# A change to a kernel

A Trainium2 kernel in raw Bass. Each change is traced through the code before it is run; then its result is given, and at the end why.

## The reference

~~~python
import numpy as np
import jax
import jax.numpy as jnp
def _softmax(x, axis=-1):
    return jax.nn.softmax(x, axis=axis)
def _gelu(x):
    return jax.nn.gelu(x, approximate=True)
def _silu(x):
    return jax.nn.silu(x)
def _sigmoid(x):
    return jax.nn.sigmoid(x)
def _layernorm(x, axis=-1, eps=1e-05):
    m = jnp.mean(x, axis=axis, keepdims=True)
    v = jnp.var(x, axis=axis, keepdims=True)
    return (x - m) / jnp.sqrt(v + eps)
def _scatter_add(tgt, idx, src, axis=0):
    return tgt.at[idx].add(src)
def _segment_sum(src, seg, n):
    return jax.ops.segment_sum(src, seg, n)
kernel_name = 'mk_adj_preln_d1_adj_r2_b4b1c4'
def setup_inputs(seed: int=0):
    np.random.seed(seed)
    _w = jnp.asarray
    def _rec_inputs():
        import jax
        import jax.numpy as jnp
        _gk = jax.random.key(seed)
        x = 7.22e-05 + 1 * jax.random.normal(jax.random.fold_in(_gk, 1), (8, 2048, 128), jnp.float32)
        _a = jax.random.bernoulli(jax.random.fold_in(_gk, 2), 0.00390625, (2048, 2048))
        _a = jnp.logical_or(_a, jnp.swapaxes(_a, -1, -2))
        _a = jnp.logical_or(_a, jnp.eye(2048, dtype=bool))
        _af = _a.astype(jnp.float32)
        _af = _af * jax.random.uniform(jax.random.fold_in(_gk, 3), (2048, 2048), jnp.float32, 0.05, 0.119748)
        adj = _af
        return (x, adj)
    x, adj = _rec_inputs()
    def _L0_gnn_setup():
        import jax, jax.numpy as jnp
        import numpy as np
        B, N, F_IN, F_OUT = (8, 2048, 128, 128)
        key = jax.random.key(seed)
        k1, k2, k3 = jax.random.split(key, 3)
        H = jax.random.normal(k1, (B, N, F_IN), dtype=jnp.float32)
        W = jax.random.normal(k2, (F_IN, F_OUT), dtype=jnp.float32) * (1.0 / np.sqrt(F_IN))
        A = jax.random.normal(k3, (N, N), dtype=jnp.float32) * (1.414 * np.sqrt(2.0 / (N + N)))
        return {'H': H, 'W': W, 'A': A}
    _L0_gnn_all = _L0_gnn_setup()
    _L0_gnn_in = {k: v for k, v in _L0_gnn_all.items() if k in ('W',)}
    del _L0_gnn_all
    return {'x': x, 'adj': adj, 'L0_gnn_W': _L0_gnn_in['W']}
def reference(x, adj, L0_gnn_W):
    import jax
    import jax.numpy as jnp
    def _L0_gnn_ref(H, W, A):
        import jax, jax.numpy as jnp
        import numpy as np
        B, N, F_IN, F_OUT = (8, 2048, 128, 128)
        HW = jnp.einsum('bnf,fo->bno', H, W)
        A_norm = jax.nn.relu((A + A.T) * 0.5)
        D = jnp.sum(A_norm, axis=1)
        D_safe = jnp.where(D > 0, D, 1.0)
        d_inv_sqrt = jnp.where(D > 0, D_safe ** (-0.5), 0.0)
        DAD = d_inv_sqrt[:, None] * A_norm * d_inv_sqrt[None, :]
        L_norm = jnp.eye(N, dtype=H.dtype) - DAD
        out = jnp.einsum('nm,bmo->bno', L_norm, HW)
        return jax.nn.relu(out)
    h = jnp.maximum(_layernorm(x, axis=-1), 0.0)
    x = x + _L0_gnn_ref(h, L0_gnn_W, adj)
    return x
_drawn_inputs = setup_inputs
def setup_inputs(seed=0):
    import zlib
    import numpy as np
    out = dict(_drawn_inputs(seed))
    spreads = {}
    factors = {}
    for name, (base, spread) in spreads.items():
        noise = np.random.default_rng([zlib.crc32(name.encode()), seed]).standard_normal(out[name].shape)
        drawn = base * np.exp(spread * noise) if base else spread * noise
        out[name] = jnp.asarray(drawn.astype(out[name].dtype))
    for name, factor in factors.items():
        out[name] = (out[name] * factor).astype(out[name].dtype)
    return out
~~~

## The kernel

This version passes the check below.

~~~python
from contextlib import ExitStack
import concourse.bass as bass
from concourse import mybir
ALU = mybir.AluOpType
ACT = mybir.ActivationFunctionType
F32 = mybir.dt.float32
F16 = mybir.dt.float16
P = 128
LN_EPS = 1e-5
LO_UP = 2048.0
G_UP = 512.0
def gnn_kernel(nc: bass.Bass, x: bass.AP, adj: bass.AP, W: bass.AP, out: bass.AP):
    B, N, F = x.shape
    NB = N // P
    CW = 512
    BPC = CW // P
    NCH = N // CW
    SLOTS = 3
    HALF = NB // 2
    assert F == P and B % 2 == 0 and NB % BPC == 0
    row_at, col_at, at = [], [], 0
    for s in range(SLOTS):
        row_at.append(at)
        at += (NB - s) * P
        col_at.append(at)
        at += (NB - 1 - s) * P
    STAGE = at
    def blocks_of(first):
        return [(j, min(BPC, NB - j)) for j in range(first, NB, BPC)]
    t_before = [sum(len(blocks_of(s)) for s in range(k)) for k in range(NB + 1)]
    f_before = [sum(len(blocks_of(s + 1)) for s in range(k)) for k in range(NB + 1)]
    with ExitStack() as ctx:
        def sb(name, shape, dt):
            return ctx.enter_context(nc.sbuf_tensor(name, shape, dt))
        def psum(name, shape, dt):
            return ctx.enter_context(nc.psum_tensor(name, shape, dt))
        def sem(name):
            return ctx.enter_context(nc.semaphore(name))
        mat = sb("mat", [P, NB, 2, N], F16)
        stage = sb("stage", [P, STAGE], F32)
        xln = sb("xln", [P, SLOTS, 2, F], F32)
        g = sb("g", [P, 2, NB, 3, F], F16)
        norm2 = sb("norm2", [P, 2, F], F32)
        w_sb = sb("w_sb", [F, F], F32)
        ident = sb("ident", [P, P], F32)
        ident16 = sb("ident16", [P, P], F16)
        ones_hi = sb("ones_hi", [P, 1], F16)
        ones_lo = sb("ones_lo", [P, 1], F16)
        minus_half = sb("minus_half", [P, NB], F32)
        rowacc = sb("rowacc", [P, NB], F32)
        deg = sb("deg", [P, NB], F32)
        stats2 = sb("stats2", [P, NB, 2, 6], F32)
        mv2 = sb("mv2", [P, NB, 2, 2], F32)
        pre3 = sb("pre3", [P, NB, 3], F32)
        inv3 = sb("inv3", [P, NB, 3], F32)
        gain2 = sb("gain2", [P, NB, 2], F32)
        y_in = sb("y_in", [P, NB], F32)
        y_out = sb("y_out", [P, NB], F32)
        stats = sb("stats", [P, NB, 6], F32)
        mv = sb("mv", [P, NB, 2], F32)
        veps = sb("veps", [P, NB], F32)
        rstd = sb("rstd", [P, NB], F32)
        gain = sb("gain", [P, NB], F32)
        xs = stage[:, 0:2 * NB * F].rearrange("p (b t f) -> p b t f", b=2, t=NB)
        at = 2 * NB * F
        norm = stage[:, at:at + NB * F].rearrange("p (t f) -> p t f", t=NB)
        at += NB * F
        u_sb = stage[:, at:at + 2 * CW].rearrange("p (s n) -> p s n", s=2)
        at += 2 * CW
        o_sb = stage[:, at:at + 2 * CW].rearrange("p (s t f) -> p s t f", s=2, f=F)
        acc = psum("acc", [P, NCH, CW], F32)
        tp = psum("tp", [P, 2, CW], F32)
        ft = psum("ft", [P, BPC, 2, P], F16)
        dps = psum("dps", [P, CW], F32)
        ident_zero = sem("ident_zero")
        ident_done = sem("ident_done")
        ident16_done = sem("ident16_done")
        consts_done = sem("consts_done")
        w_here = sem("w_here")
        row_here = [sem(f"row_here{s}") for s in range(SLOTS)]
        col_here = [sem(f"col_here{s}") for s in range(SLOTS)]
        xln_here = [sem(f"xln_here{s}") for s in range(SLOTS)]
        adjT_ready = sem("adjT_ready")
        sum_done = sem("sum_done")
        relu_done = sem("relu_done")
        hi_done = sem("hi_done")
        lo_done = sem("lo_done")
        colsum_done = sem("colsum_done")
        deg_done = sem("deg_done")
        stats2_done = sem("stats2_done")
        mv2_done = sem("mv2_done")
        pre3_done = sem("pre3_done")
        inv3_done = sem("inv3_done")
        gain2_done = sem("gain2_done")
        norm2_done = sem("norm2_done")
        ghi2_done = sem("ghi2_done")
        glo2_done = sem("glo2_done")
        gneg2_done = sem("gneg2_done")
        diag_done = sem("diag_done")
        diag_hi_done = sem("diag_hi_done")
        shell_done = sem("shell_done")
        matT_ready = sem("matT_ready")
        matT_stored = sem("matT_stored")
        y_done = sem("y_done")
        x_here = [sem(f"x_here{s}") for s in range(2)]
        acc_ready = sem("acc_ready")
        u_ready = sem("u_ready")
        uw_ready = sem("uw_ready")
        relu_out_done = sem("relu_out_done")
        add_done = sem("add_done")
        stored = [sem(f"stored{s}") for s in range(2)]
        stats_done = sem("stats_done")
        mv_done = sem("mv_done")
        veps_done = sem("veps_done")
        rstd_done = sem("rstd_done")
        gain_done = sem("gain_done")
        norm_done = sem("norm_done")
        ghi_done = sem("ghi_done")
        glo_done = sem("glo_done")
        gneg_done = sem("gneg_done")
        x_blocks = x.rearrange("b (t p) f -> b p t f", p=P)
        out_blocks = out.rearrange("b (t p) f -> b p t f", p=P)
        def row_part(k, j, n):
            o = row_at[k % SLOTS] + (j - k) * P
            return stage[:, o:o + n * P]
        def col_part(k, j):
            o = col_at[k % SLOTS] + (j - k - 1) * P
            return stage[:, o:o + P]
        block = ctx.enter_context(nc.Block())
        @block.sync
        def _(sp):
            def load_shell(k):
                slot = k % SLOTS
                if k >= SLOTS:
                    sp.wait_ge(shell_done, k - SLOTS + 1)
                sp.dma_start(row_part(k, k, NB - k), adj[k * P:(k + 1) * P, k * P:N]).then_inc(row_here[slot], 16)
                if k + 1 < NB:
                    dst = stage[:, col_at[slot]:col_at[slot] + (NB - 1 - k) * P]
                    sp.dma_start(dst.rearrange("p (j c) -> p j c", c=P),
                                 adj[(k + 1) * P:N, k * P:(k + 1) * P].rearrange("(j p) c -> p j c", p=P)
                                 ).then_inc(col_here[slot], 16)
                sp.dma_start(xln[:, slot], x[0:2, k * P:(k + 1) * P, :].rearrange("b p f -> p b f")
                             ).then_inc(xln_here[slot], 16)
            for k in range(NB):
                load_shell(k)
                if k == 0:
                    sp.dma_start(w_sb[:, :], W).then_inc(w_here, 16)
            def load_x(b, par):
                for h in range(2):
                    ts = slice(h * HALF, (h + 1) * HALF)
                    sp.dma_start(xs[:, par, ts, :], x_blocks[b, :, ts, :]).then_inc(x_here[par], 16)
            sp.wait_ge(shell_done, NB)
            load_x(0, 0)
            load_x(1, 1)
            def store(b, j, par):
                sp.wait_ge(add_done, NCH * b + j + 1)
                sp.dma_start(out_blocks[b, :, j * BPC:(j + 1) * BPC, :], o_sb[:, par]).then_inc(stored[par], 16)
            for j in range(NCH):
                store(0, j, j % 2)
            with sp.Fori(0, B // 2 - 1) as i:
                for b, par in ((2 * i + 1, 1), (2 * i + 2, 0)):
                    sp.wait_ge(add_done, NCH * b)
                    load_x(b + 1, 1 - par)
                    for j in range(NCH):
                        store(b, j, j % 2)
            for j in range(NCH):
                store(B - 1, j, j % 2)
            for s in range(2):
                sp.wait_ge(stored[s], 16 * B * NCH // 2)
        @block.gpsimd
        def _(pool):
            nc.gpsimd.memset(ident[:, :], 0.0).then_inc(ident_zero, 1)
            pool.wait_ge(ident_zero, 1)
            nc.gpsimd.affine_select(out=ident[:, :], in_=ident[:, :], compare_op=ALU.not_equal, fill=1.0,
                                    base=0, pattern=[[-1, P]], channel_multiplier=1).then_inc(ident_done, 1)
            nc.gpsimd.memset(ones_hi[:, :], -LO_UP).then_inc(consts_done, 1)
            nc.gpsimd.memset(ones_lo[:, :], 1.0).then_inc(consts_done, 1)
            nc.gpsimd.memset(minus_half[:, :], -0.5).then_inc(consts_done, 1)
            pool.wait_ge(consts_done, 3)
            for k in range(NB):
                pool.wait_ge(mv2_done, k + 1)
                nc.gpsimd.tensor_scalar(pre3[:, k, 0:2], mv2[:, k, :, 1], LN_EPS, None, ALU.add
                                        ).then_inc(pre3_done, 1)
                pool.wait_ge(deg_done, k + 1)
                nc.gpsimd.tensor_scalar(pre3[:, k, 2:3], deg[:, k:k + 1], 0.0, deg[:, k:k + 1], ALU.is_le, ALU.add
                                        ).then_inc(pre3_done, 1)
                pool.wait_ge(pre3_done, 2 * k + 2)
                nc.gpsimd.tensor_tensor(inv3[:, k, :], pre3[:, k, :], minus_half[:, 0:3], ALU.pow
                                        ).then_inc(inv3_done, 1)
                pool.wait_ge(inv3_done, k + 1)
                nc.gpsimd.tensor_scalar(gain2[:, k, :], inv3[:, k, 0:2], inv3[:, k, 2:3], G_UP, ALU.mult, ALU.mult
                                        ).then_inc(gain2_done, 1)
                pool.wait_ge(ghi2_done, k + 1)
                nc.gpsimd.tensor_scalar(g[:, :, k, 2, :], g[:, :, k, 0, :], -1.0 / LO_UP, 1.0, ALU.mult, ALU.mult
                                        ).then_inc(gneg2_done, 1)
            nc.gpsimd.tensor_scalar(y_in[:, :], inv3[:, :, 2], G_UP, 1.0, ALU.mult, ALU.mult).then_inc(y_done, 1)
            nc.gpsimd.tensor_scalar(y_out[:, :], inv3[:, :, 2], LO_UP / G_UP, 1.0, ALU.mult, ALU.mult
                                    ).then_inc(y_done, 1)
            pool.wait_ge(y_done, 2)
            def add_x(b, j, par):
                pool.wait_ge(relu_out_done, NCH * b + j + 1)
                o = o_sb[:, j % 2]
                nc.gpsimd.tensor_tensor(o, o, xs[:, par, j * BPC:(j + 1) * BPC, :], ALU.add).then_inc(add_done, 1)
            def gains(b):
                pool.wait_ge(mv_done, b - 1)
                nc.gpsimd.nop(nofuse=True)
                nc.gpsimd.tensor_scalar(veps[:, :], mv[:, :, 1], LN_EPS, None, ALU.add).then_inc(veps_done, 1)
                pool.wait_ge(veps_done, b - 1)
                nc.gpsimd.tensor_tensor(rstd[:, :], veps[:, :], minus_half[:, :], ALU.pow).then_inc(rstd_done, 1)
                pool.wait_ge(rstd_done, b - 1)
                nc.gpsimd.tensor_tensor(gain[:, :], rstd[:, :], y_in[:, :], ALU.mult).then_inc(gain_done, 1)
            def g_neg(b, h, par):
                pool.wait_ge(glo_done, 2 * (b - 2) + h + 1)
                nc.gpsimd.nop(nofuse=True)
                t = slice(h * HALF, (h + 1) * HALF)
                nc.gpsimd.tensor_scalar(g[:, par, t, 2, :], g[:, par, t, 0, :], -1.0 / LO_UP, 1.0,
                                        ALU.mult, ALU.mult).then_inc(gneg_done, 1)
            pool.wait_ge(x_here[0], 32)
            for j in range(NCH - 1):
                add_x(0, j, 0)
            with pool.Fori(0, B // 2 - 1) as i:
                for b, par in ((2 * i + 1, 1), (2 * i + 2, 0)):
                    add_x(b - 1, NCH - 1, 1 - par)
                    gains(b + 1)
                    pool.wait_ge(x_here[par], 32 * (i + 2 - par))
                    add_x(b, 0, par)
                    g_neg(b + 1, 0, 1 - par)
                    add_x(b, 1, par)
                    g_neg(b + 1, 1, 1 - par)
                    add_x(b, 2, par)
            add_x(B - 2, NCH - 1, 0)
            for j in range(NCH):
                add_x(B - 1, j, 1)
        @block.vector
        def _(dve):
            def sums(k):
                for i, (j, n) in enumerate(blocks_of(k)):
                    c = t_before[k] + i
                    if i == 0:
                        dve.wait_ge(row_here[k % SLOTS], 16 * (k // SLOTS + 1))
                    dve.wait_ge(adjT_ready, c + 1)
                    nc.vector.tensor_tensor(row_part(k, j, n), row_part(k, j, n), tp[:, c % 2, 0:n * P], ALU.add
                                            ).then_inc(sum_done, 1)
            def statistics2(k):
                dve.wait_ge(xln_here[k % SLOTS], 16 * (k // SLOTS + 1))
                for b in range(2):
                    nc.vector.bn_stats(stats2[:, k, b, :], xln[:, k % SLOTS, b, :]).then_inc(stats2_done, 1)
                dve.wait_ge(stats2_done, 2 * k + 2)
                nc.vector.bn_aggr(mv2[:, k, 0, :], stats2[:, k, 0, :])
                nc.vector.bn_aggr(mv2[:, k, 1, :], stats2[:, k, 1, :]).then_inc(mv2_done, 1)
            def lo_half(k):
                if k + 1 < NB:
                    dve.wait_ge(hi_done, k + 1)
                    nc.vector.scalar_tensor_tensor(
                        out=mat[:, k, 1, (k + 1) * P:N], in0=mat[:, k, 0, (k + 1) * P:N], scalar=LO_UP,
                        in1=row_part(k, k + 1, NB - 1 - k), op0=ALU.mult, op1=ALU.add).then_inc(lo_done, 1)
            def finish(k):
                d = row_part(k, k, 1)
                dve.wait_ge(gain2_done, k + 1)
                for b in range(2):
                    nc.vector.tensor_scalar(norm2[:, b, :], xln[:, k % SLOTS, b, :], mv2[:, k, b, 0:1],
                                            gain2[:, k, b:b + 1], ALU.subtract, ALU.mult).then_inc(norm2_done, 1)
                if k == 0:
                    dve.wait_ge(ident_done, 1)
                nc.vector.scalar_tensor_tensor(out=d, in0=ident[:, :], scalar=pre3[:, k, 2:3], in1=d,
                                               op0=ALU.mult, op1=ALU.subtract).then_inc(diag_done, 1)
                dve.wait_ge(ghi2_done, k + 1)
                nc.vector.scalar_tensor_tensor(out=g[:, :, k, 1, :], in0=norm2[:, :, :], scalar=0.0,
                                               in1=g[:, :, k, 0, :], op0=ALU.max, op1=ALU.subtract
                                               ).then_inc(glo2_done, 1)
                dve.wait_ge(diag_hi_done, k + 1)
                nc.vector.scalar_tensor_tensor(
                    out=mat[:, k, 1, k * P:(k + 1) * P], in0=mat[:, k, 0, k * P:(k + 1) * P], scalar=LO_UP,
                    in1=d, op0=ALU.mult, op1=ALU.subtract).then_inc(shell_done, 1)
            dve.wait_ge(ident_done, 1)
            nc.vector.tensor_copy(ident16[:, :], ident[:, :]).then_inc(ident16_done, 1)
            sums(0)
            statistics2(0)
            lo_half(0)
            finish(0)
            sums(1)
            for k in range(NB):
                if k + 1 < NB:
                    lo_half(k + 1)
                    statistics2(k + 1)
                    finish(k + 1)
                if k + 2 < NB:
                    sums(k + 2)
            def layernorm(b, b_index, par):
                dve.wait_ge(x_here[par], 32 * (b_index + 1))
                for t in range(NB):
                    i = nc.vector.bn_stats(stats[:, t, :], xs[:, par, t, :])
                i.then_inc(stats_done, 1)
                dve.wait_ge(stats_done, b - 1)
                nc.vector.nop(nofuse=True)
                for t in range(NB):
                    i = nc.vector.bn_aggr(mv[:, t, :], stats[:, t, :])
                i.then_inc(mv_done, 1)
                dve.wait_ge(gain_done, b - 1)
                for h in range(2):
                    for t in range(HALF):
                        tt = h * HALF + t
                        i = nc.vector.tensor_scalar(norm[:, tt, :], xs[:, par, tt, :], mv[:, tt, 0:1],
                                                    gain[:, tt:tt + 1], ALU.subtract, ALU.mult)
                    i.then_inc(norm_done, 1)
                    dve.wait_ge(ghi_done, 2 * (b - 2) + h + 1)
                    ts = slice(h * HALF, (h + 1) * HALF)
                    nc.vector.scalar_tensor_tensor(out=g[:, par, ts, 1, :], in0=norm[:, ts, :], scalar=0.0,
                                                   in1=g[:, par, ts, 0, :], op0=ALU.max, op1=ALU.subtract
                                                   ).then_inc(glo_done, 1)
            with dve.Fori(0, B // 2 - 1) as i:
                layernorm(2 * i + 2, i + 1, 0)
                layernorm(2 * i + 3, i + 1, 1)
        @block.scalar
        def _(act):
            def relu_hi(k):
                act.wait_ge(sum_done, t_before[k + 1])
                r = row_part(k, k, NB - k)
                nc.scalar.activation(r, r, ACT.Relu, scale=0.5 * LO_UP, accum_out=rowacc[:, k:k + 1]
                                     ).then_inc(relu_done, 1)
                act.wait_ge(relu_done, k + 1)
                if k + 1 < NB:
                    nc.scalar.activation(mat[:, k, 0, (k + 1) * P:N], row_part(k, k + 1, NB - 1 - k), ACT.Copy,
                                         scale=-1.0 / LO_UP).then_inc(hi_done, 1)
            def degree(k):
                act.wait_ge(relu_done, k + 1)
                if k == 0:
                    nc.scalar.activation(deg[:, 0:1], rowacc[:, 0:1], ACT.Copy).then_inc(deg_done, 1)
                else:
                    act.wait_ge(colsum_done, k)
                    nc.scalar.activation(deg[:, k:k + 1], dps[:, k:k + 1], ACT.Identity, bias=rowacc[:, k:k + 1]
                                         ).then_inc(deg_done, 1)
            def finish(k):
                act.wait_ge(norm2_done, 2 * k + 2)
                nc.scalar.activation(g[:, :, k, 0, :], norm2[:, :, :], ACT.Relu).then_inc(ghi2_done, 1)
                act.wait_ge(diag_done, k + 1)
                nc.scalar.activation(mat[:, k, 0, k * P:(k + 1) * P], row_part(k, k, 1), ACT.Copy,
                                     scale=1.0 / LO_UP).then_inc(diag_hi_done, 1)
            relu_hi(0)
            degree(0)
            finish(0)
            relu_hi(1)
            for k in range(NB):
                if k + 1 < NB:
                    degree(k + 1)
                    finish(k + 1)
                for i, (j, n) in enumerate(blocks_of(k + 1)):
                    act.wait_ge(matT_ready, f_before[k] + i + 1)
                    nc.scalar.activation(mat[:, j:j + n, :, k * P:(k + 1) * P], ft[:, 0:n], ACT.Copy
                                         ).then_inc(matT_stored, 1)
                if k + 2 < NB:
                    relu_hi(k + 2)
            def u_copy(c, j):
                act.wait_ge(acc_ready, c + 1)
                nc.scalar.activation(u_sb[:, j % 2], acc[:, j, :], ACT.Copy).then_inc(u_ready, 1)
            def relu_out(c, j, first_users):
                act.wait_ge(uw_ready, c + 1)
                if first_users is not None:
                    act.wait_ge(stored[j % 2], 16 * first_users)
                for t in range(BPC):
                    i = nc.scalar.activation(o_sb[:, j % 2, t, :], tp[:, j % 2, t * P:(t + 1) * P], ACT.Relu,
                                             scale=y_out[:, j * BPC + t:j * BPC + t + 1])
                i.then_inc(relu_out_done, 1)
            act.wait_ge(y_done, 2)
            u_copy(0, 0)
            u_copy(1, 1)
            for j in range(2, NCH):
                act.wait_ge(uw_ready, j - 1)
                u_copy(j, j)
                relu_out(j - 2, j - 2, None)
            relu_out(NCH - 2, NCH - 2, 1)
            def g_hi(b, h, par):
                act.wait_ge(norm_done, 2 * (b - 2) + h + 1)
                ts = slice(h * HALF, (h + 1) * HALF)
                if h == 0:
                    act.wait_ge(acc_ready, NCH * (b - 1))
                nc.scalar.activation(g[:, par, ts, 0, :], norm[:, ts, :], ACT.Relu).then_inc(ghi_done, 1)
            def batch(b, par, ln):
                for j in range(NCH):
                    if ln and j >= NCH - 2:
                        g_hi(b + 1, j - (NCH - 2), 1 - par)
                    c = NCH * b + j
                    act.wait_ge(uw_ready, c - 1)
                    u_copy(c, j)
                    relu_out(c - 1, (j - 1) % NCH, 2 * b + (j - 1) // 2)
            with act.Fori(0, B // 2 - 1) as i:
                batch(2 * i + 1, 1, True)
                batch(2 * i + 2, 0, True)
            batch(B - 1, 1, False)
            relu_out(NCH * B - 1, NCH - 1, (NCH * B - 1) // 2)
        @block.tensor
        def _(pe):
            def adj_transposes(k, i, j, n):
                c = t_before[k] + i
                if i == 0:
                    pe.wait_ge(row_here[k % SLOTS], 16 * (k // SLOTS + 1))
                    if k + 1 < NB:
                        pe.wait_ge(col_here[k % SLOTS], 16 * (k // SLOTS + 1))
                if c >= 2:
                    pe.wait_ge(sum_done, c - 1)
                for b in range(n):
                    src = row_part(k, k, 1) if j + b == k else col_part(k, j + b)
                    t = nc.tensor.transpose(tp[:, c % 2, b * P:(b + 1) * P], src, ident[:, :])
                t.then_inc(adjT_ready, 1)
            def mat_transposes(k, i, j, n):
                c = f_before[k] + i
                if c >= 1:
                    pe.wait_ge(matT_stored, c)
                for b in range(n):
                    for h in range(2):
                        t = nc.tensor.transpose(ft[:, b, h, :], mat[:, k, h, (j + b) * P:(j + b + 1) * P],
                                                ident16[:, :])
                t.then_inc(matT_ready, 1)
            def column_sums(k):
                pe.wait_ge(lo_done, k + 1)
                if k >= 1:
                    pe.wait_ge(deg_done, k + 1)
                for j in range(k + 1, NB):
                    for h, ones in ((0, ones_hi), (1, ones_lo)):
                        m = nc.tensor.matmul(dps[:, j:j + 1], mat[:, k, h, j * P:(j + 1) * P], ones[:, :],
                                             start=(k == 0 and j == 1 and h == 0), stop=False,
                                             skip_group_check=True)
                m.then_inc(colsum_done, 1)
            def products(m, j, par):
                cols = slice(j * CW, (j + 1) * CW)
                nc.tensor.matmul(acc[:, j, :], g[:, par, m, 0, :], mat[:, m, 0, cols], start=(m == 0), stop=False)
                nc.tensor.matmul(acc[:, j, :], g[:, par, m, 1, :], mat[:, m, 0, cols], start=False, stop=False)
                return nc.tensor.matmul(acc[:, j, :], g[:, par, m, 2, :], mat[:, m, 1, cols],
                                        start=False, stop=(m == NB - 1))
            def times_w(c, j, ordinary):
                pe.wait_ge(u_ready, c + 1)
                if ordinary:
                    pe.wait_ge(relu_out_done, c - 1)
                for t in range(BPC):
                    i = nc.tensor.matmul(tp[:, j % 2, t * P:(t + 1) * P], u_sb[:, j % 2, t * P:(t + 1) * P],
                                         w_sb[:, :], start=True, stop=True)
                i.then_inc(uw_ready, 1)
            pe.wait_ge(ident_done, 1)
            pe.wait_ge(ident16_done, 1)
            pe.wait_ge(consts_done, 2)
            for k in range(2):
                for i, (j, n) in enumerate(blocks_of(k)):
                    adj_transposes(k, i, j, n)
            for k in range(NB):
                if k + 1 < NB:
                    column_sums(k)
                if k >= 1:
                    pe.wait_ge(matT_stored, f_before[k])
                pe.wait_ge(glo2_done, k + 1)
                pe.wait_ge(gneg2_done, k + 1)
                pe.wait_ge(shell_done, k + 1)
                ahead = blocks_of(k + 2) if k + 2 < NB else []
                mirror = blocks_of(k + 1)
                for j in range(NCH):
                    last = products(k, j, 0)
                    if k == NB - 1:
                        last.then_inc(acc_ready, 1)
                        if j == 1:
                            pe.wait_ge(w_here, 16)
                        if j >= 1:
                            times_w(j - 1, j - 1, j - 1 >= 2)
                    if j < len(ahead):
                        adj_transposes(k + 2, j, *ahead[j])
                    if j < len(mirror):
                        mat_transposes(k, j, *mirror[j])
            def batch(b, par, waits_for_g=True):
                for j in range(NCH):
                    c = NCH * b + j
                    pe.wait_ge(u_ready, c - NCH + 1)
                    for m in range(NB):
                        if waits_for_g and j == 0 and m % HALF == 0:
                            pe.wait_ge(glo_done, 2 * (b - 2) + m // HALF + 1)
                            pe.wait_ge(gneg_done, 2 * (b - 2) + m // HALF + 1)
                        last = products(m, j, par)
                    last.then_inc(acc_ready, 1)
                    times_w(c - 1, (j - 1) % NCH, True)
            batch(1, 1, waits_for_g=False)
            with pe.Fori(1, B // 2) as i:
                batch(2 * i, 0)
                batch(2 * i + 1, 1)
            times_w(NCH * B - 1, NCH - 1, True)
_INS = ['x', 'adj', 'L0_gnn_W']
_OUTS = [((8, 2048, 128), 'float32')]
def kernel(**inputs):
    import numpy as _np
    import concourse.bacc as _bacc
    from concourse import mybir as _mybir
    from concourse.bass_utils import run_bass_kernel_spmd as _run
    nc = _bacc.Bacc("TRN2", target_bir_lowering=False, num_devices=1)
    arrays, args = {}, []
    for name in _INS:
        a = _np.ascontiguousarray(inputs[name])
        arrays[f"in_{name}_dram"] = a
        args.append(nc.dram_tensor(f"in_{name}_dram", a.shape, _mybir.dt.from_np(a.dtype), kind="ExternalInput").ap())
    for i, (shape, dtype) in enumerate(_OUTS):
        dt = _mybir.dt.from_np(_np.dtype(dtype))
        args.append(nc.dram_tensor(f"out_{i}_dram", shape, dt, kind="ExternalOutput").ap())
    gnn_kernel(nc, *args)
    r = _run(nc, [arrays], core_ids=[0])
    got = tuple(r.results[0][f"out_{i}_dram"] for i in range(len(_OUTS)))
    return got[0]
~~~

## The check

Each version is built for the chip and then run in the instruction-level simulator with its race detector on. The run must end, and the outputs must be finite and agree with the reference within bounds. A version can fail by a data race, a semaphore race, a deadlock, NaN or inf, wrong values, a read of memory that it has not written, or a refusal by the build. The simulator fills memory that was never written with NaN and refuses most reads of bytes that still belong to an earlier tile.

## Change 1, to the kernel above

~~~diff
--- before.py
+++ after.py
@@ -15,13 +15,14 @@
     CW = 512
     BPC = CW // P
     NCH = N // CW
-    SLOTS = 3
+    ROWS, COLS, XLN, DIAG = 3, 2, 5, 4
     HALF = NB // 2
     assert F == P and B % 2 == 0 and NB % BPC == 0
     row_at, col_at, at = [], [], 0
-    for s in range(SLOTS):
+    for s in range(ROWS):
         row_at.append(at)
         at += (NB - s) * P
+    for s in range(COLS):
         col_at.append(at)
         at += (NB - 1 - s) * P
     STAGE = at
@@ -38,8 +39,9 @@
             return ctx.enter_context(nc.semaphore(name))
         mat = sb("mat", [P, NB, 2, N], F16)
         stage = sb("stage", [P, STAGE], F32)
-        xln = sb("xln", [P, SLOTS, 2, F], F32)
+        xln = sb("xln", [P, XLN, 2, F], F32)
         g = sb("g", [P, 2, NB, 3, F], F16)
+        diag = sb("diag", [P, DIAG, P], F32)
         norm2 = sb("norm2", [P, 2, F], F32)
         w_sb = sb("w_sb", [F, F], F32)
         ident = sb("ident", [P, P], F32)
@@ -77,9 +79,10 @@
         ident16_done = sem("ident16_done")
         consts_done = sem("consts_done")
         w_here = sem("w_here")
-        row_here = [sem(f"row_here{s}") for s in range(SLOTS)]
-        col_here = [sem(f"col_here{s}") for s in range(SLOTS)]
-        xln_here = [sem(f"xln_here{s}") for s in range(SLOTS)]
+        row_here = [sem(f"row_here{s}") for s in range(ROWS)]
+        col_here = [sem(f"col_here{s}") for s in range(COLS)]
+        xln_here = [sem(f"xln_here{s}") for s in range(XLN)]
+        piece_here = [sem(f"piece_here{i}") for i in range(NCH)]
         adjT_ready = sem("adjT_ready")
         sum_done = sem("sum_done")
         relu_done = sem("relu_done")
@@ -96,6 +99,7 @@
         ghi2_done = sem("ghi2_done")
         glo2_done = sem("glo2_done")
         gneg2_done = sem("gneg2_done")
+        diag_copied = sem("diag_copied")
         diag_done = sem("diag_done")
         diag_hi_done = sem("diag_hi_done")
         shell_done = sem("shell_done")
@@ -121,29 +125,48 @@
         x_blocks = x.rearrange("b (t p) f -> b p t f", p=P)
         out_blocks = out.rearrange("b (t p) f -> b p t f", p=P)
         def row_part(k, j, n):
-            o = row_at[k % SLOTS] + (j - k) * P
+            o = row_at[k % ROWS] + (j - k) * P
             return stage[:, o:o + n * P]
         def col_part(k, j):
-            o = col_at[k % SLOTS] + (j - k - 1) * P
+            o = col_at[k % COLS] + (j - k - 1) * P
             return stage[:, o:o + P]
+        def row_loads(k):
+            return k // ROWS + (k % ROWS != 0)
+        def col_loads(k):
+            return k // COLS + (k % COLS != 0)
         block = ctx.enter_context(nc.Block())
         @block.sync
         def _(sp):
             def load_shell(k):
-                slot = k % SLOTS
-                if k >= SLOTS:
-                    sp.wait_ge(shell_done, k - SLOTS + 1)
-                sp.dma_start(row_part(k, k, NB - k), adj[k * P:(k + 1) * P, k * P:N]).then_inc(row_here[slot], 16)
+                if k >= ROWS:
+                    sp.wait_ge(lo_done, k - ROWS + 1)
+                    sp.wait_ge(diag_copied, k - ROWS + 1)
+                sp.dma_start(row_part(k, k, NB - k), adj[k * P:(k + 1) * P, k * P:N]).then_inc(row_here[k % ROWS], 16)
                 if k + 1 < NB:
-                    dst = stage[:, col_at[slot]:col_at[slot] + (NB - 1 - k) * P]
+                    if k >= COLS:
+                        sp.wait_ge(adjT_ready, t_before[k - COLS + 1])
+                    dst = stage[:, col_at[k % COLS]:col_at[k % COLS] + (NB - 1 - k) * P]
                     sp.dma_start(dst.rearrange("p (j c) -> p j c", c=P),
                                  adj[(k + 1) * P:N, k * P:(k + 1) * P].rearrange("(j p) c -> p j c", p=P)
-                                 ).then_inc(col_here[slot], 16)
-                sp.dma_start(xln[:, slot], x[0:2, k * P:(k + 1) * P, :].rearrange("b p f -> p b f")
-                             ).then_inc(xln_here[slot], 16)
-            for k in range(NB):
+                                 ).then_inc(col_here[k % COLS], 16)
+                load_xln(k)
+            def load_xln(k):
+                if k >= XLN:
+                    sp.wait_ge(norm2_done, 2 * (k - XLN + 1))
+                sp.dma_start(xln[:, k % XLN], x[0:2, k * P:(k + 1) * P, :].rearrange("b p f -> p b f")
+                             ).then_inc(xln_here[k % XLN], 16)
+            for i, (j, n) in enumerate(blocks_of(0)):
+                sp.dma_start(row_part(0, j, n), adj[0:P, j * P:(j + n) * P]).then_inc(piece_here[i], 16)
+                jc, nc_ = (1, n - 1) if j == 0 else (j, n)
+                dst = stage[:, col_at[0] + (jc - 1) * P:col_at[0] + (jc - 1 + nc_) * P]
+                sp.dma_start(dst.rearrange("p (j c) -> p j c", c=P),
+                             adj[jc * P:(jc + nc_) * P, 0:P].rearrange("(j p) c -> p j c", p=P)
+                             ).then_inc(piece_here[i], 16)
+                if i == 0:
+                    load_xln(0)
+            for k in range(1, NB):
                 load_shell(k)
-                if k == 0:
+                if k == 1:
                     sp.dma_start(w_sb[:, :], W).then_inc(w_here, 16)
             def load_x(b, par):
                 for h in range(2):
@@ -177,7 +200,14 @@
             nc.gpsimd.memset(ones_lo[:, :], 1.0).then_inc(consts_done, 1)
             nc.gpsimd.memset(minus_half[:, :], -0.5).then_inc(consts_done, 1)
             pool.wait_ge(consts_done, 3)
+            def copy_diag(k):
+                pool.wait_ge(relu_done, k + 1)
+                if k >= DIAG:
+                    pool.wait_ge(shell_done, k - DIAG + 1)
+                nc.gpsimd.tensor_copy(diag[:, k % DIAG, :], row_part(k, k, 1)).then_inc(diag_copied, 1)
             for k in range(NB):
+                if k < 3:
+                    copy_diag(k)
                 pool.wait_ge(mv2_done, k + 1)
                 nc.gpsimd.tensor_scalar(pre3[:, k, 0:2], mv2[:, k, :, 1], LN_EPS, None, ALU.add
                                         ).then_inc(pre3_done, 1)
@@ -193,6 +223,8 @@
                 pool.wait_ge(ghi2_done, k + 1)
                 nc.gpsimd.tensor_scalar(g[:, :, k, 2, :], g[:, :, k, 0, :], -1.0 / LO_UP, 1.0, ALU.mult, ALU.mult
                                         ).then_inc(gneg2_done, 1)
+                if 3 <= k + 2 < NB:
+                    copy_diag(k + 2)
             nc.gpsimd.tensor_scalar(y_in[:, :], inv3[:, :, 2], G_UP, 1.0, ALU.mult, ALU.mult).then_inc(y_done, 1)
             nc.gpsimd.tensor_scalar(y_out[:, :], inv3[:, :, 2], LO_UP / G_UP, 1.0, ALU.mult, ALU.mult
                                     ).then_inc(y_done, 1)
@@ -233,18 +265,20 @@
                 add_x(B - 1, j, 1)
         @block.vector
         def _(dve):
-            def sums(k):
-                for i, (j, n) in enumerate(blocks_of(k)):
+            def sums(k, first=0, last=NCH):
+                for i, (j, n) in list(enumerate(blocks_of(k)))[first:last]:
                     c = t_before[k] + i
-                    if i == 0:
-                        dve.wait_ge(row_here[k % SLOTS], 16 * (k // SLOTS + 1))
+                    if k == 0:
+                        dve.wait_ge(piece_here[i], 32)
+                    elif i == 0:
+                        dve.wait_ge(row_here[k % ROWS], 16 * row_loads(k))
                     dve.wait_ge(adjT_ready, c + 1)
                     nc.vector.tensor_tensor(row_part(k, j, n), row_part(k, j, n), tp[:, c % 2, 0:n * P], ALU.add
                                             ).then_inc(sum_done, 1)
             def statistics2(k):
-                dve.wait_ge(xln_here[k % SLOTS], 16 * (k // SLOTS + 1))
+                dve.wait_ge(xln_here[k % XLN], 16 * (k // XLN + 1))
                 for b in range(2):
-                    nc.vector.bn_stats(stats2[:, k, b, :], xln[:, k % SLOTS, b, :]).then_inc(stats2_done, 1)
+                    nc.vector.bn_stats(stats2[:, k, b, :], xln[:, k % XLN, b, :]).then_inc(stats2_done, 1)
                 dve.wait_ge(stats2_done, 2 * k + 2)
                 nc.vector.bn_aggr(mv2[:, k, 0, :], stats2[:, k, 0, :])
                 nc.vector.bn_aggr(mv2[:, k, 1, :], stats2[:, k, 1, :]).then_inc(mv2_done, 1)
@@ -255,13 +289,12 @@
                         out=mat[:, k, 1, (k + 1) * P:N], in0=mat[:, k, 0, (k + 1) * P:N], scalar=LO_UP,
                         in1=row_part(k, k + 1, NB - 1 - k), op0=ALU.mult, op1=ALU.add).then_inc(lo_done, 1)
             def finish(k):
-                d = row_part(k, k, 1)
+                d = diag[:, k % DIAG, :]
                 dve.wait_ge(gain2_done, k + 1)
                 for b in range(2):
-                    nc.vector.tensor_scalar(norm2[:, b, :], xln[:, k % SLOTS, b, :], mv2[:, k, b, 0:1],
+                    nc.vector.tensor_scalar(norm2[:, b, :], xln[:, k % XLN, b, :], mv2[:, k, b, 0:1],
                                             gain2[:, k, b:b + 1], ALU.subtract, ALU.mult).then_inc(norm2_done, 1)
-                if k == 0:
-                    dve.wait_ge(ident_done, 1)
+                dve.wait_ge(diag_copied, k + 1)
                 nc.vector.scalar_tensor_tensor(out=d, in0=ident[:, :], scalar=pre3[:, k, 2:3], in1=d,
                                                op0=ALU.mult, op1=ALU.subtract).then_inc(diag_done, 1)
                 dve.wait_ge(ghi2_done, k + 1)
@@ -274,18 +307,22 @@
                     in1=d, op0=ALU.mult, op1=ALU.subtract).then_inc(shell_done, 1)
             dve.wait_ge(ident_done, 1)
             nc.vector.tensor_copy(ident16[:, :], ident[:, :]).then_inc(ident16_done, 1)
+            statistics2(0)
             sums(0)
-            statistics2(0)
+            sums(1)
             lo_half(0)
             finish(0)
-            sums(1)
-            for k in range(NB):
-                if k + 1 < NB:
-                    lo_half(k + 1)
-                    statistics2(k + 1)
-                    finish(k + 1)
+            lo_half(1)
+            sums(2)
+            for k in range(NB - 1):
+                statistics2(k + 1)
+                if k + 3 < NB:
+                    sums(k + 3, 0, 2)
+                finish(k + 1)
+                if k + 3 < NB:
+                    sums(k + 3, 2)
                 if k + 2 < NB:
-                    sums(k + 2)
+                    lo_half(k + 2)
             def layernorm(b, b_index, par):
                 dve.wait_ge(x_here[par], 32 * (b_index + 1))
                 for t in range(NB):
@@ -313,15 +350,22 @@
                 layernorm(2 * i + 3, i + 1, 1)
         @block.scalar
         def _(act):
-            def relu_hi(k):
+            def relu(k):
                 act.wait_ge(sum_done, t_before[k + 1])
                 r = row_part(k, k, NB - k)
                 nc.scalar.activation(r, r, ACT.Relu, scale=0.5 * LO_UP, accum_out=rowacc[:, k:k + 1]
                                      ).then_inc(relu_done, 1)
-                act.wait_ge(relu_done, k + 1)
+            def hi_half(k):
                 if k + 1 < NB:
+                    act.wait_ge(relu_done, k + 1)
                     nc.scalar.activation(mat[:, k, 0, (k + 1) * P:N], row_part(k, k + 1, NB - 1 - k), ACT.Copy,
                                          scale=-1.0 / LO_UP).then_inc(hi_done, 1)
+            def mirror(k, i):
+                if i < len(blocks_of(k + 1)):
+                    j, n = blocks_of(k + 1)[i]
+                    act.wait_ge(matT_ready, f_before[k] + i + 1)
+                    nc.scalar.activation(mat[:, j:j + n, :, k * P:(k + 1) * P], ft[:, 0:n], ACT.Copy
+                                         ).then_inc(matT_stored, 1)
             def degree(k):
                 act.wait_ge(relu_done, k + 1)
                 if k == 0:
@@ -334,22 +378,27 @@
                 act.wait_ge(norm2_done, 2 * k + 2)
                 nc.scalar.activation(g[:, :, k, 0, :], norm2[:, :, :], ACT.Relu).then_inc(ghi2_done, 1)
                 act.wait_ge(diag_done, k + 1)
-                nc.scalar.activation(mat[:, k, 0, k * P:(k + 1) * P], row_part(k, k, 1), ACT.Copy,
+                nc.scalar.activation(mat[:, k, 0, k * P:(k + 1) * P], diag[:, k % DIAG, :], ACT.Copy,
                                      scale=1.0 / LO_UP).then_inc(diag_hi_done, 1)
-            relu_hi(0)
+            relu(0)
             degree(0)
+            hi_half(0)
             finish(0)
-            relu_hi(1)
+            relu(1)
+            hi_half(1)
             for k in range(NB):
                 if k + 1 < NB:
                     degree(k + 1)
+                if k + 2 < NB:
+                    relu(k + 2)
+                mirror(k, 0)
+                if k + 2 < NB:
+                    hi_half(k + 2)
+                mirror(k, 1)
+                if k + 1 < NB:
                     finish(k + 1)
-                for i, (j, n) in enumerate(blocks_of(k + 1)):
-                    act.wait_ge(matT_ready, f_before[k] + i + 1)
-                    nc.scalar.activation(mat[:, j:j + n, :, k * P:(k + 1) * P], ft[:, 0:n], ACT.Copy
-                                         ).then_inc(matT_stored, 1)
-                if k + 2 < NB:
-                    relu_hi(k + 2)
+                mirror(k, 2)
+                mirror(k, 3)
             def u_copy(c, j):
                 act.wait_ge(acc_ready, c + 1)
                 nc.scalar.activation(u_sb[:, j % 2], acc[:, j, :], ACT.Copy).then_inc(u_ready, 1)
@@ -392,10 +441,12 @@
         def _(pe):
             def adj_transposes(k, i, j, n):
                 c = t_before[k] + i
-                if i == 0:
-                    pe.wait_ge(row_here[k % SLOTS], 16 * (k // SLOTS + 1))
+                if k == 0:
+                    pe.wait_ge(piece_here[i], 32)
+                elif i == 0:
+                    pe.wait_ge(row_here[k % ROWS], 16 * row_loads(k))
                     if k + 1 < NB:
-                        pe.wait_ge(col_here[k % SLOTS], 16 * (k // SLOTS + 1))
+                        pe.wait_ge(col_here[k % COLS], 16 * col_loads(k))
                 if c >= 2:
                     pe.wait_ge(sum_done, c - 1)
                 for b in range(n):
@@ -438,18 +489,18 @@
             pe.wait_ge(ident_done, 1)
             pe.wait_ge(ident16_done, 1)
             pe.wait_ge(consts_done, 2)
-            for k in range(2):
+            for k in range(3):
                 for i, (j, n) in enumerate(blocks_of(k)):
                     adj_transposes(k, i, j, n)
+                if k == 1:
+                    column_sums(0)
             for k in range(NB):
-                if k + 1 < NB:
-                    column_sums(k)
                 if k >= 1:
                     pe.wait_ge(matT_stored, f_before[k])
                 pe.wait_ge(glo2_done, k + 1)
                 pe.wait_ge(gneg2_done, k + 1)
                 pe.wait_ge(shell_done, k + 1)
-                ahead = blocks_of(k + 2) if k + 2 < NB else []
+                ahead = blocks_of(k + 3) if k + 3 < NB else []
                 mirror = blocks_of(k + 1)
                 for j in range(NCH):
                     last = products(k, j, 0)
@@ -460,9 +511,11 @@
                         if j >= 1:
                             times_w(j - 1, j - 1, j - 1 >= 2)
                     if j < len(ahead):
-                        adj_transposes(k + 2, j, *ahead[j])
+                        adj_transposes(k + 3, j, *ahead[j])
                     if j < len(mirror):
                         mat_transposes(k, j, *mirror[j])
+                if k + 2 < NB:
+                    column_sums(k + 1)
             def batch(b, par, waits_for_g=True):
                 for j in range(NCH):
                     c = NCH * b + j
~~~

### Trace

**Step 1. Diff, in order.**
- `SLOTS` becomes `ROWS, COLS, XLN, DIAG = 3, 2, 5, 4`; the `stage` offsets change.
- `xln` grows to 5 slots; new F32 tile `diag`, 4 slots.
- Semaphores `row_here` x3, `col_here` x2, `xln_here` x5; new `piece_here` x4 and `diag_copied`.
- `row_part`, `col_part` use the new moduli; `row_loads`, `col_loads` are new.
- SP: the `shell_done` wait is replaced by `lo_done`, `diag_copied`, `adjT_ready` and `norm2_done`; shell 0 comes in four pieces; W loads at k == 1.
- Pool: `copy_diag` at the start of k < 3 and at the end when `3 <= k + 2 < NB`.
- DVE: `sums` is sliced, `finish` works on `diag`, and the order changes.
- ACT: `relu_hi` is split, mirrors are interleaved.
- PE: three shells of transposes in front, `k + 3` ahead, `column_sums` moved.

**Step 2. Space.** NB = 16. Rows hold 16+15+14 = 45 blocks and columns 15+14 = 29, so `STAGE` = 74·128 = 9472 floats against 87·128 before. The later views need 4096+2048+1024+1024 = 8192 floats, which fit. `xln` and `diag` add 4096 B while `stage` shrinks by 6656 B.

**Step 3. Load counts.** Is shell 0's missing `row_here` increment accounted for? `row_loads`: k=1 gives 1, k=3 gives 1, k=4 gives 2, k=6 gives 2. Slot 0 is first incremented by shell 3, so these match. `col_loads`: k=1 gives 1, k=2 gives 1, k=3 gives 2. These match too. Each `piece_here[i]` receives two DMAs and every wait asks for 32, the full sum, which the Trainium skill's DMA page requires. Piece 0's column part is blocks 1 to 3 at offset 0, and `col_part(0, 1)` is at that offset.

**Step 4. Column and xln slots.** Shell 2's column load waits `adjT_ready >= t_before[1]` = 4, meaning all of shell 0's transposes, its only readers. Shell 3 waits for 8. `xln` for k=5 waits `norm2_done >= 2`, both of shell 0's normalisations, and its `bn_stats` precede those through `mv2` and `gain2`. Both reuses are ordered.

**Step 5. PSUM.** `tp` bank c%2 is rewritten only after `sum_done >= c - 1`, so sum c-2 has finished; DVE still takes sums in increasing c. `ft` waits `matT_stored >= c`. `dps`: `column_sums(k)` waits `deg_done >= k+1` for k ≥ 1, and `degree(k)` waits `colsum_done >= k`. `column_sums(0)` has no reader to avoid, since `degree(0)` reads only `rowacc`. The loop tail gives `column_sums` 1 to 14, so none is missing.

**Step 6. Do the four queues block each other?** Prologue: PE's `column_sums(0)` needs `lo_half(0)`, which follows `sums(1)`, whose transposes are already issued; ACT has passed `hi_half(0)`. In a middle trip m, PE's `mat_transposes(m, 1)` needs `mirror(m,0)`, behind `degree(m+1)` (column sums from PE trip m-1) and `relu(m+2)` (sums from DVE trip m-1). `mat_transposes(m,3)` needs `mirror(m,2)`, behind ACT `finish(m+1)`, which needs DVE `norm2`. DVE first does `sums(m+3, 0, 2)`, whose transposes PE issues at j = 0 and 1. Pool's gain for m+1 needs `deg_done >= m+2` and the preceding `copy_diag(m+2)`, which needs `relu(m+2)`; both are earlier on ACT. At the end, `lo_half(15)` and `hi_half(15)` are empty and nobody waits for a sixteenth increment. No cycle appears.

**Step 7. Pool's first trips.** Written out:
- k=0: `copy_diag(0)`, work; `3 <= 2` is false.
- k=1: `copy_diag(1)`, work; `3 <= 3` is true, so `copy_diag(3)`.
- k=2: `copy_diag(2)`, work, then `copy_diag(4)`.
- k=3: work, `copy_diag(5)`, and so on up to 15.

The copy order is 0, 1, 3, 2, 4, 5. Therefore `diag_copied` reaches 3 through the copy of shell 3, and shell 2's copy brings it to 4. Can `copy_diag(3)` run at all in that place? It needs `relu_done >= 4`: `relu(3)` is in ACT trip 1 after `degree(2)`, which needs `column_sums(1)` at the end of PE trip 0. Of Pool's loop, that trip needs nothing beyond the copies and the work for shells 0 and 1, which Pool has already produced. `shell_done` is not waited for at k=3. So it runs.

**Step 8. Who relies on the value 3?** SP in `load_shell(5)` does `sp.wait_ge(lo_done, 3)` and `sp.wait_ge(diag_copied, 3)`, then writes `row_part(5, 5, 11)`. 5 % 3 = 2, the slot of shell 2, and the write starts at `row_at[2]`. `row_part(2, 2, 1)`, the source of `copy_diag(2)`, is exactly the first 128 floats there. The wait for 3 is met by shell 3's copy, with shell 2's not yet done.

Does another wait put the DMA behind `copy_diag(2)`? `lo_done` 3 is `lo_half(2)` in DVE trip 0, which depends on `hi_half(2)` and not on Pool's copy. SP's earlier waits for shell 4 are `lo_done >= 2`, `diag_copied >= 2`, and `adjT_ready >= t_before[3]`, shell 2's transposes. None follows `copy_diag(2)`. The xln load of shell 4 waits for nothing. So the DMA write and the Pool read of the same SBUF bytes have no order. Pool's queue order places the read after the increment SP waited for, which is the wrong side.

**Step 9. The DVE reader of the same count.** `finish(2)` waits `diag_copied >= 3` before using `diag[:, 2, :]`, so that wait alone is too weak. It also waits `gain2_done >= 3`, from Pool trip 2, behind `copy_diag(2)` and through waits on Pool results; the GPSIMD queue is FIFO per core and the partitions match. That access is probably covered. From count 4 onward the set of copies is complete again: shell 6's load waits for 4, by which time 0 to 3 are copied. Only shell 5's load is exposed.

**Step 10. Remaining places.** `copy_diag(k)` for k ≥ 4 waits `shell_done >= k - 3`, so its `diag` slot is free. Pool copies SBUF to SBUF in F32, which is legal. `mat` mirrors still precede `products` through `matT_stored >= f_before[k]`. `load_x` follows `shell_done >= 16`, past all row readers.

**Step 11. Weighing.** The fault is one missing order: shell 5's row DMA against `copy_diag(2)`. Time may favour the copy, because it is issued right after shell 3's copy and a DMA has a start-up latency, so values would probably stay right. A detector that goes by ordering should report it regardless. No deadlock, unwritten read or build rule was found that comes first. The forecast is a data race on `stage`, with a small chance that the run escapes it.

Verdict before the run: it fails with a data race (chance of passing: 14 in 100).

### Result

The version failed with a data race.

~~~text
RaceCondition: Single-core race (core 0)
WRITE(stage) without proper synchronization with prior op READ(stage) which is Pool instruction #24, but this WRITE is only synchronized with Pool instructions through #23. The current op is SDMA packets on HWDGE queue of SP (qSPDynamicHW) engines 0,1,2,3,4,5,6,7,8,9,10,11,12,13,14,15 (#22 on engine 0).
Prior Instruction I-314 :  PL TensorCopy wait:S[relu_done]>=3 out=[dt.float32@diag_set+256:[[512, 128], [1, 128]]] in=[dt.float32@stage_set+3968:[[9472, 128], [1, 128]]]  update:S[diag_copied]++1
Current Instruction I-83 :  SP DMACopy wait:S[diag_copied]>=3 out=[dt.float32@stage_set+3968:[[9472, 128], [1, 1408]]] in=[dt.float32@in_adj_dram_set+1311360:[[2048, 128], [1, 1408]]] queue=qSPDynamicHW mode=Copy oob_is_err=True cce_op=AluOpType.bypass single_packet=False ant_dge_precooked=True  update:S[row_here2]+=16
~~~

## Trying a fix

Steps 7 and 8 found this: I-314 is `copy_diag(2)`, Pool #24, and I-83 is shell 5's row load, released by `diag_copied` at 3 through Pool #23. Copies must count in shell order, so `copy_diag(2)` belongs before `copy_diag(3)`; this also repairs the weak wait in `finish(2)`.

~~~diff
--- before.py
+++ after.py
@@ -207,5 +207,5 @@
                 nc.gpsimd.tensor_copy(diag[:, k % DIAG, :], row_part(k, k, 1)).then_inc(diag_copied, 1)
             for k in range(NB):
-                if k < 3:
+                if k < 2:
                     copy_diag(k)
                 pool.wait_ge(mv2_done, k + 1)
@@ -224,4 +224,6 @@
                 nc.gpsimd.tensor_scalar(g[:, :, k, 2, :], g[:, :, k, 0, :], -1.0 / LO_UP, 1.0, ALU.mult, ALU.mult
                                         ).then_inc(gneg2_done, 1)
+                if k == 1:
+                    copy_diag(2)
                 if 3 <= k + 2 < NB:
                     copy_diag(k + 2)
~~~

Pool now copies 0, 1, 2, 3, 4 and so on, each once, so every `diag_copied` threshold covers all lower shells. The new risk is a blocked queue, but `copy_diag(2)` needs only `relu(2)`, which ACT issues before the `relu(3)` that the following copy already needed. The waits of SP keep their counts and space is unchanged. A second race hidden by the first is the remaining doubt. Chance of passing: 90 in 100.

The patched version passed the check.

The run confirms that Pool's copies in shell order leave no report and no deadlock; the patched version was not run on a chip. The patch cures the fault: copy 2 now increments before copy 3, and copy 3 still runs before Pool's work for shell 2. It gives up no look-ahead, slot or other part of the change. In `finish(2)`, which `gain2_done` already put behind copy 2, the wait for `diag_copied` at 3 now covers that copy by itself, so no other place is left to mend.

## Why change 1 failed

`diag_copied` counts Pool copies, while `sp.wait_ge(diag_copied, k - ROWS + 1)` reads the count as "shells up to k - ROWS are copied". The rule comes from the code and the message: a wait for n covers a shell's copy only if that copy's increment is always among the first n.

Before the change, SP waited for `shell_done`, which the last instruction of DVE's `finish` raised in shell order, after the readers of the row slot.

On a chip nothing orders the two either. Copy 2 directly follows the increment, and the skill's DMA page gives HWDGE about 0.6 µs to first byte, so the read likely wins. Actual damage is not run.

The trace in hindsight. Steps 7 and 8 decided it, and they hold: the hand-written copy order, then the wait for 3 set against slot 5 % 3. The message confirms both.

Recounted and matching: the stage, `xln` and `diag` sizes, the load counts, the transpose thresholds 4 and 8, `column_sums` 1 to 14, and the wait for 4 by shell 6.

Step 9's "probably covered" holds by the code, since `gain2_done` 3 comes from Pool work behind copy 2. The failing run stopped at the SP pair, so its result does not settle it. The pass of the patched version supports step 6 only in part, because its copy order differs, though copy 3 keeps its place before Pool's work for shell 2. Step 11's timing remark stays not run.

To carry over. When a change moves a counted operation relative to others on the same semaphore, write out the order of the increments for the first trips. Check that the first n increments still include every item that a wait for n has to cover, especially where the prologue and the look-ahead branch meet.
